# Three-layer recurrent scan followed by masked attention with a conditioning key

A Trainium2 kernel in raw Bass, and a series of changes to it. Each change is traced through the code, then its result is given.

The kernel first runs a chunked scan with one gated layer and two tanh layers, whose results are added into `X`, and then computes attention over `X` one batch at a time. `attention_batch` works through 16 units, one for each head group and query chunk of 128 rows. The tensor engine makes scores in banks 0 to 3, transposes probabilities through banks 4 and 5, makes the q, k, v and image products in bank 6 and weighs the values in bank 7. The vector engine adds masks, takes maxima and normalises; the scalar engine does the exponentials and evacuates transposes; GpSimd builds `q_alone` and refills the masked columns of `probs`, a ring of three slots. Each engine runs its own unrolled program, and counted semaphores such as `turned`, `turn_kept`, `scores_done` and `maxima_ready` order them.

## The inputs

The reference program's inputs, by name, type and shape:

~~~text
x: float32 [8, 512, 512]
cond_1024: float32 [8, 512]
mask_Bx1x1xS_ff0: float32 [8, 1, 1, 512]
L0_cond_w_W: float32 [1024, 1024]
L0_cond_w_b: float32 [1024]
L0_cond_wx_W: float32 [512, 512]
L0_cond_wx_b: float32 [512]
L0_cond_wh_W: float32 [512, 512]
L0_cond_wh_b: float32 [512]
L1_cond_Wx: float32 [512, 512]
L1_cond_Wh: float32 [512, 512]
L1_cond_b: float32 [512]
L2_cond_Wx: float32 [512, 512]
L2_cond_Wh: float32 [512, 512]
L2_cond_b: float32 [512]
L3_cond_c_attn_w: float32 [512, 1536]
L3_cond_c_attn_b: float32 [1536]
L3_cond_c_proj_w: float32 [512, 512]
L3_cond_c_proj_b: float32 [512]
L3_cond_uk_w: float32 [512, 512]
L3_cond_uk_b: float32 [512]
L3_cond_uv_w: float32 [512, 512]
L3_cond_uv_b: float32 [512]
~~~

## The kernel

This version passes the check below. Parts that the changes do not touch are left out, as marked.

~~~python
from contextlib import ExitStack
import concourse.bass as bass
from concourse import mybir
F32 = mybir.dt.float32
ALU = mybir.AluOpType
ACT = mybir.ActivationFunctionType
AX = mybir.AxisListType
P = 128
B, T, D = 8, 512, 512
KC = D // P
CH = 16
NCH = T // CH
N = CH * B
ROUNDS = NCH + 4
G0 = 3 * KC
XW = G0 + KC
SLOTS = 2
BIAS_ROWS = [("w_b", 8), ("wh_b", 4), ("wx_b", 4), ("b1", 4), ("b2", 4),
             ("qkv_b", 12), ("proj_b", 4), ("uk_b", 4), ("uv_b", 4)]
BIAS_AT = {}
_at = 0
for _name, _n in BIAS_ROWS:
    BIAS_AT[_name] = _at
    _at += _n
NBIAS = _at
# ... lines 26 to 53 left out
def clear_signals(nc, mem):
    nc.all_engine_barrier(sems_to_clear=mem.sem_range)
def scan_rounds(nc, mem, sems, first, times):
    plans = [plan(first), plan(first + 1)]
    steps = [(u, t) for u in range(2) for t in range(CH)]
    S = len(steps)
# ... lines 60 to 66 left out
def scan_block(nc, mem, sems, plans, steps, S, first, i):
    s = sems
    X, stage, h0, h12, xw0, xw12 = mem.X, mem.stage, mem.h0, mem.h12, mem.xw0, mem.xw12
    def counts(per_step):
        out = [0]
        for u, t in steps:
            out.append(out[-1] + per_step(u, t))
        return out
# ... lines 75 to 92 left out
    def before(u, t):
        return (u, t - 1) if t else (1 - u, CH - 1)
    with nc.Block(no_gpsimd_drain=True) as block:
        @block.tensor
        def _(pe):
            def main0(n, u, t):
                if n0[n]:
                    pe.wait_ge(s.h0_new, n0[n])
                us, ts = before(u, t)
                for k in range(KC):
                    for j in range(KC):
                        mm = pe.matmul(mem.ps0[32 * j:32 * j + B, 0:G0 // KC * P],
                                       h0[:, us, k, ts, :], mem.wh0[:, k, j, :],
                                       start=(k == 0), stop=(k == KC - 1))
                mm.then_inc(s.main0_done, 1)
            def main12(n, u, t, ks):
                if n12[n] and ks[0] == 0:
                    pe.wait_ge(s.h12_new, n12[n])
                us, ts = before(u, t)
                for k in ks:
                    for l in plans[u]["scan12"]:
                        for j in range(2):
                            at = 32 * (2 * l + j)
                            mm = pe.matmul(mem.ps12[at:at + B, 0:2 * P],
                                           h12[:, us, l, k, ts, :],
                                           mem.wh12[:, l, k, 2 * P * j:2 * P * (j + 1)],
                                           start=(k == 0), stop=(k == KC - 1))
                if ks[-1] == KC - 1:
                    mm.then_inc(s.main12_done, 1)
            fill = 0
            for n, (u, t) in enumerate(steps):
                p = plans[u]
                if p["scan0"]:
                    main0(n, u, t)
                if p["scan12"]:
                    main12(n, u, t, (0, 1))
                if p["scan0"]:
                    pe.wait_ge(s.rows0_copied, n0[n] + 1)
                    for g in range(G0 // KC):
                        mm = pe.transpose(mem.tp0[:, g * P:(g + 1) * P],
                                          mem.rows0[:, g * P:(g + 1) * P], mem.ident[:, :])
                    mm.then_inc(s.turned0, 1)
                if p["scan12"]:
                    main12(n, u, t, (2, 3))
                for layer, g in p["fills"][t]:
                    pe.wait_ge(s.chunk_op, staged[u, layer])
                    if fill >= 2:
                        pe.wait_ge(s.fill_kept, fill - 1)
                    w = mem.wx[layer]
                    for k in range(KC):
                        mm = pe.matmul(mem.fillps[fill % 2][:, 0:N], w[:, k, g * P:(g + 1) * P],
                                       stage[layer][:, k, :], start=(k == 0), stop=(k == KC - 1))
                    mm.then_inc(s.fill_done, 1)
                    fill += 1
                if p["scan12"]:
                    pe.wait_ge(s.rows12_copied, n12[n] + 1)
                    for g in range(2):
                        mm = pe.transpose(mem.tp12[:, g * P:(g + 1) * P],
                                          mem.rows12[:, g * P:(g + 1) * P], mem.ident[:, :])
                    mm.then_inc(s.turned12, 1)
        @block.scalar
        def _(act):
            def tanh12(n, u, t):
                act.wait_ge(s.pre12, n12[n] + 1)
                ls = plans[u]["scan12"]
                l0, l1 = 2 * ls[0], 2 * ls[-1] + 2
                nc.scalar.activation(
                    h12[:, u, :, :, t, :].rearrange("p l (j g) b -> p g (l j) b", g=2)[:, :, l0:l1, :],
                    mem.sum12[:, :, l0:l1, :], ACT.Tanh).then_inc(s.h12_new, 1)
            for n, (u, t) in enumerate(steps):
                p = plans[u]
                if n:
                    v, w = steps[n - 1]
                    if plans[v]["scan12"]:
                        tanh12(n - 1, v, w)
                if n == CH and p["scan12"] and nchunk[CH]:
                    act.wait_ge(s.chunk_op, nchunk[CH])
                if p["scan0"]:
                    act.wait_ge(s.main0_done, n0[n] + 1)
                    nc.scalar.copy(mem.rows0[:, :], mem.ps0[:, 0:G0 // KC * P]).then_inc(s.rows0_copied, 1)
                    act.wait_ge(s.pre0, n0[n] + 1)
                    nc.scalar.activation(mem.gates0[:, :, :], mem.pre0[:, 0:2 * KC, :],
                                         ACT.Sigmoid).then_inc(s.gates0, 1)
                    act.wait_ge(s.memory0, n0[n] + 1)
                    nc.scalar.activation(mem.tanh0[:, :, :], mem.mem0[:, :, :],
                                         ACT.Tanh).then_inc(s.tanh0, 1)
                if p["scan12"]:
                    act.wait_ge(s.main12_done, n12[n] + 1)
                    nc.scalar.copy(mem.rows12[:, :], mem.ps12[:, 0:2 * P]).then_inc(s.rows12_copied, 1)
            u, t = steps[-1]
            if plans[u]["scan12"]:
                tanh12(S - 1, u, t)
        @block.vector
        def _(dve):
# ... lines 187 to 196 left out
            def keep_fills(u, t):
                for layer, g in plans[u]["fills"][t]:
# ... lines 199 to 207 left out
                    nc.vector.tensor_scalar(
                        dst, mem.fillps[(kept[0] - 1) % 2][:, 0:N].rearrange("p (t b) -> p t b", b=B),
                        mem.biasT[:, bias:bias + 1], None, ALU.add).then_inc(s.fill_kept, 1)
            for n, (u, t) in enumerate(steps):
                p = plans[u]
# ... lines 213 to 243 left out
        def _(pool):
            def x_chunk(c):
                if i is None:
                    return X[:, :, :, c * CH:(c + 1) * CH]
                return X[:, :, :, bass.ds(i * (2 * CH) + c * CH, CH)]
            done = 0
            for n, (u, t) in enumerate(steps):
                p = plans[u]
                for kind, layer, c in p["chunk_ops"][t]:
                    if kind == "stage":
                        if done:
                            pool.wait_ge(s.chunk_op, done)
                        if u and (0, layer) in last_fill:
                            pool.wait_ge(s.fill_done, last_fill[0, layer])
                        nc.gpsimd.tensor_copy(
                            stage[layer][:, :, :].rearrange("p k (t b) -> p k b t", b=B),
                            x_chunk(c)).then_inc(s.chunk_op, 1)
                    else:
                        if u:
                            if layer == 0:
                                pool.wait_ge(s.h0_new, n0[CH])
                            else:
                                pool.wait_ge(s.h12_new, n12[CH])
                        ring = h0[:, 1 - u, :, :, :] if layer == 0 else h12[:, 1 - u, layer - 1, :, :, :]
                        nc.gpsimd.tensor_tensor(x_chunk(c), x_chunk(c),
                                                ring.rearrange("p k t b -> p k b t"),
                                                ALU.add).then_inc(s.chunk_op, 1)
                    done += 1
                if p["scan0"]:
                    us, ts = before(u, t)
                    if n0[n]:
                        pool.wait_ge(s.h0_new, n0[n])
                    pool.wait_ge(s.gates0, n0[n] + 1)
                    nc.gpsimd.tensor_scalar(mem.keep0[:, :, :], mem.gates0[:, KC:2 * KC, :],
                                            -1.0, 1.0, ALU.mult, ALU.add).then_inc(s.blend0, 1)
                    nc.gpsimd.tensor_tensor(mem.held0[:, :, :], mem.gates0[:, KC:2 * KC, :],
                                            h0[:, us, :, ts, :], ALU.mult).then_inc(s.blend0, 1)
def add_last_chunk(nc, mem):
    with nc.Block(no_gpsimd_drain=True) as block:
        @block.gpsimd
        def _(pool):
            last = mem.X[:, :, :, T - CH:T]
            nc.gpsimd.tensor_tensor(last, last,
                                    mem.h12[:, (NCH - 1) % 2, 1, :, :, :].rearrange("p k t b -> p k b t"), ALU.add)
def setup(nc, mem, sems, a):
    s = sems
    NT = T // P
# ... lines 291 to 304 left out
    XR = 4
    with nc.Block(no_gpsimd_drain=True) as block:
        @block.sync
        def _(sp):
            sp.dma_start(mem.cond_rows[0:B, :], a["cond"]).then_inc(s.small_in, 16)
            for name, n in BIAS_ROWS:
                at = BIAS_AT[name]
                sp.dma_start(mem.bias_rows[at:at + n, :],
                             a[names[name]].rearrange("(r c) -> r c", c=P)).then_inc(s.small_in, 16)
            for q, (b, tc) in enumerate(tiles):
                if q >= XR:
                    sp.wait_ge(s.x_turned, q - XR + 1)
                sp.dma_start(mem.xrows[:, q % XR, :],
                             a["x"][b, tc * P:(tc + 1) * P, :]).then_inc(s.x_in[q % XR], 16)
        @block.scalar
        def _(act):
            for dst, src in loads:
                act.dma_start(dst, src).then_inc(s.weights_in, 16)
            for q, (b, tc) in enumerate(tiles):
                if q % 2:
                    act.wait_ge(s.x_turned, q + 1)
                    nc.scalar.copy(mem.X[:, :, b, tc * P:(tc + 1) * P],
                                   mem.xps[q % 2][:, :].rearrange("p (k t) -> p k t", k=KC)).then_inc(s.x_kept1, 1)
            act.wait_ge(s.weights_in, 16 * len(loads))
        @block.gpsimd
        def _(pool):
            nc.gpsimd.memset(mem.ident[:, :], 0.0).then_inc(s.ident, 1)
            pool.wait_ge(s.ident, 1)
            nc.gpsimd.affine_select(out=mem.ident[:, :], in_=mem.ident[:, :], compare_op=ALU.not_equal,
                                    fill=1.0, base=0, pattern=[[-1, P]],
                                    channel_multiplier=1).then_inc(s.ident, 1)
            nc.gpsimd.memset(mem.xw0[:, :, G0 - KC:G0, :, :], 0.0).then_inc(s.zeroed, 1)
            pool.wait_ge(s.x_kept0, len(tiles) // 2)
            pool.wait_ge(s.x_kept1, len(tiles) // 2)
            nc.gpsimd.tensor_copy(mem.stage[0][:, :, :].rearrange("p k (t b) -> p k b t", b=B),
                                  mem.X[:, :, :, 0:CH]).then_inc(s.chunk_op, 1)
        @block.tensor
        def _(pe):
            pe.wait_ge(s.ident, 2)
            pe.wait_ge(s.small_in, 16 * (1 + len(BIAS_ROWS)))
            for k in range(KC):
                pe.transpose(mem.fillps[0][:, B * k:B * (k + 1)],
                             mem.cond_rows[0:B, k * P:(k + 1) * P], mem.ident[0:B, 0:B])
            pe.transpose(mem.fillps[1][:, 0:NBIAS], mem.bias_rows[0:NBIAS, :],
                         mem.ident[0:NBIAS, 0:NBIAS]).then_inc(s.small_turned, 1)
            for q in range(len(tiles)):
                pe.wait_ge(s.x_in[q % XR], 16 * (q // XR + 1))
                if q >= 2:
                    pe.wait_ge(s.x_kept0 if q % 2 == 0 else s.x_kept1, q // 2)
                for k in range(KC):
                    mm = pe.transpose(mem.xps[q % 2][:, k * P:(k + 1) * P],
                                      mem.xrows[:, q % XR, k * P:(k + 1) * P], mem.ident[:, :])
                mm.then_inc(s.x_turned, 1)
            pe.wait_ge(s.weights_in, 16 * len(loads))
            pe.wait_ge(s.chunk_op, 1)
            pe.wait_ge(s.small_kept, 1)
            for f, (layer, g) in enumerate(fills_of(-1)):
                if f >= 2:
                    pe.wait_ge(s.fill_kept, f - 1)
                for k in range(KC):
                    mm = pe.matmul(mem.fillps[f % 2][:, 0:N], mem.wx[0][:, k, g * P:(g + 1) * P],
                                   mem.stage[0][:, k, :], start=(k == 0), stop=(k == KC - 1))
                mm.then_inc(s.fill_done, 1)
        @block.vector
        def _(dve):
            nc.vector.memset(mem.ps0[:, :], 0.0)
            nc.vector.memset(mem.ps12[:, :], 0.0)
            dve.wait_ge(s.small_turned, 1)
            nc.vector.tensor_copy(mem.biasT[:, :], mem.fillps[1][:, 0:NBIAS]).then_inc(s.bias_kept, 1)
            cond = mem.fillps[0][:, 0:B * KC].rearrange("p (k b) -> p k b", b=B)
            nc.vector.tensor_copy(mem.h0[:, 1, :, CH - 1, :], cond)
            nc.vector.tensor_copy(mem.h12[:, 1, 0, :, CH - 1, :], cond)
            nc.vector.tensor_copy(mem.h12[:, 1, 1, :, CH - 1, :], cond)
            nc.vector.tensor_copy(mem.condT[:, :, :], cond).then_inc(s.small_kept, 1)
            dve.wait_ge(s.bias_kept, 1)
            dve.wait_ge(s.zeroed, 1)
            for slot in range(SLOTS):
                for g in range(KC):
                    at = BIAS_AT["wh_b"] + g
                    addend = mem.xw0[:, slot, G0 - KC + g, :, :]
                    nc.vector.tensor_scalar(addend, addend, mem.biasT[:, at:at + 1], None, ALU.add)
            for q, (b, tc) in enumerate(tiles):
                if q % 2 == 0:
                    dve.wait_ge(s.x_turned, q + 1)
                    nc.vector.tensor_copy(mem.X[:, :, b, tc * P:(tc + 1) * P],
                                          mem.xps[q % 2][:, :].rearrange("p (k t) -> p k t", k=KC)).then_inc(s.x_kept0, 1)
            for f, (layer, g) in enumerate(fills_of(-1)):
                dve.wait_ge(s.fill_done, f + 1)
                at = g if g < 2 * KC else g + KC
                bias = BIAS_AT["w_b"] + g if g < 2 * KC else BIAS_AT["wx_b"] + g - 2 * KC
                nc.vector.tensor_scalar(mem.xw0[:, 0, at, :, :],
                                        mem.fillps[f % 2][:, 0:N].rearrange("p (t b) -> p t b", b=B),
                                        mem.biasT[:, bias:bias + 1], None, ALU.add).then_inc(s.fill_kept, 1)
HG = 4
HPG = 4
HD = P // HPG
QC = T // P
UNITS = HG * QC
RING = 3
LAG = 2
TURNS = HPG + 1
MASK_OUT = -10000.0
FAR_DOWN = -1.0e30
LOWEST = -3.0e38
TRI = [0, P, 3 * P, 6 * P, 10 * P]
def attention_setup(nc, mem, sems, a):
    s = sems
    uk_rows, uv_rows = mem.probsT[:, 0, :, :], mem.probsT[:, 1, :, :]
    ukT, uvT = mem.probsT[:, 2, :, :], mem.probsT[:, 3, :, :]
    turns = [(rows, dst, o, k) for rows, dst in ((uk_rows, ukT), (uv_rows, uvT)) for k in range(KC) for o in range(KC)]
    NTURN = len(turns) // KC
    with nc.Block(no_gpsimd_drain=True) as block:
        @block.sync
        def _(sp):
            sp.dma_start(uk_rows, a["uk_w"].rearrange("(o p) n -> p o n", p=P)).then_inc(s.image_in, 16)
            sp.dma_start(uv_rows, a["uv_w"].rearrange("(o p) n -> p o n", p=P)).then_inc(s.image_in, 16)
            sp.dma_start(mem.row_biases[0:1, 0, :],
                         a["qkv_b"][2 * D:3 * D].rearrange("(o n) -> o n", o=1)).then_inc(s.small_in, 16)
            sp.dma_start(mem.row_biases[0:1, 1, :],
                         a["proj_b"].rearrange("(o n) -> o n", o=1)).then_inc(s.small_in, 16)
            sp.dma_start(mem.w_qkv[:, :, :], a["qkv_w"].rearrange("(k p) n -> p k n", p=P)).then_inc(s.weights_in, 16)
            sp.dma_start(mem.w_proj[:, :, :], a["proj_w"].rearrange("(k p) n -> p k n", p=P)).then_inc(s.weights_in, 16)
            sp.wait_ge(s.weights_in, 32)
        @block.gpsimd
        def _(pool):
            nc.gpsimd.memset(mem.ones[:, :], 1.0).then_inc(s.ident, 1)
            nc.gpsimd.memset(mem.drop_masked[:, :], 0.0).then_inc(s.zeroed, 1)
            nc.gpsimd.memset(mem.drop_kept[:, :], LOWEST).then_inc(s.zeroed, 1)
            pool.wait_ge(s.zeroed, 2)
            nc.gpsimd.affine_select(out=mem.drop_masked[:, :], in_=mem.drop_masked[:, :],
                                    compare_op=ALU.is_ge, fill=FAR_DOWN, base=0,
                                    pattern=[[-1, P]], channel_multiplier=1).then_inc(s.zeroed, 1)
            nc.gpsimd.affine_select(out=mem.drop_kept[:, :], in_=mem.drop_kept[:, :],
                                    compare_op=ALU.is_ge, fill=0.0, base=0,
                                    pattern=[[-1, P]], channel_multiplier=1).then_inc(s.zeroed, 1)
            nc.gpsimd.memset(mem.k_image[:, :, :, :], 0.0).then_inc(s.image_zero, 1)
            nc.gpsimd.memset(mem.v_image[:, :, :, :], 0.0).then_inc(s.image_zero, 1)
        @block.tensor
        def _(pe):
            pe.wait_ge(s.ident, 1)
            pe.wait_ge(s.small_in, 32)
            for q in range(2):
                mm = pe.matmul(mem.banks[q][:, :], mem.ones[0:1, :], mem.row_biases[0:1, q, :],
                               start=True, stop=True)
            mm.then_inc(s.rows_made, 1)
            pe.wait_ge(s.image_in, 32)
            for q in range(NTURN):
                if q >= 2:
                    pe.wait_ge(s.turn_kept, q - 1)
                for r in range(KC):
                    rows, dst, o, k = turns[q * KC + r]
                    mm = pe.transpose(mem.banks[2 + q % 2][:, o * P:(o + 1) * P],
                                      rows[:, o, k * P:(k + 1) * P], mem.ident[:, :])
                mm.then_inc(s.turned, 1)
            pe.wait_ge(s.turn_kept, NTURN)
            for q, wT in enumerate((ukT, uvT)):
                for o in range(KC):
                    for k in range(KC):
                        mm = pe.matmul(mem.banks[4 + q][:, B * o:B * (o + 1)],
                                       wT[:, k, o * P:(o + 1) * P], mem.condT[:, k, :],
                                       start=(k == 0), stop=(k == KC - 1))
            mm.then_inc(s.image_made, 1)
        @block.vector
        def _(dve):
            nc.vector.memset(mem.head_rows[:, :], 0.0).then_inc(s.head_zero, 1)
            dve.wait_ge(s.head_zero, 1)
            for g in range(HPG):
                nc.vector.memset(mem.head_rows[HD * g:HD * (g + 1), g:g + 1], 1.0)
            dve.wait_ge(s.rows_made, 1)
            for q in range(2):
                nc.vector.tensor_copy(mem.bias_tiles[:, q, :], mem.banks[q][:, :])
            for q in range(NTURN):
                dve.wait_ge(s.turned, q + 1)
                _, dst, _, k = turns[q * KC]
                nc.vector.tensor_copy(dst[:, k, :], mem.banks[2 + q % 2][:, :]).then_inc(s.turn_kept, 1)
            dve.wait_ge(s.image_made, 1)
            dve.wait_ge(s.image_zero, 2)
            for q, (dst, name) in enumerate(((mem.k_image, "uk_b"), (mem.v_image, "uv_b"))):
                for hg in range(HG):
                    for g in range(HPG):
                        rows = slice(HD * g, HD * (g + 1))
                        col = BIAS_AT[name] + hg
                        nc.vector.tensor_scalar(dst[rows, :, hg, g], mem.banks[4 + q][rows, B * hg:B * (hg + 1)],
                                                mem.biasT[rows, col:col + 1], None, ALU.add)
            at = BIAS_AT["qkv_b"]
            nc.vector.tensor_scalar(mem.q_bias[:, :], mem.biasT[:, at:at + HG], HD ** -0.5, None, ALU.mult)
def attention_batch(nc, mem, sems, a, out, b):
    s = sems
    units = [(hg, qc) for hg in range(HG) for qc in range(QC)]
    at_start = [("k", 0), ("q", 0), ("image", 0)]
    at_step = {i: [] for i in range(UNITS)}
    for qc in range(QC):
        at_step[qc].append(("v", qc))
    for hg in range(1, HG):
        at_step[QC * hg - 3].append(("k", hg))
        at_step[QC * hg - 1].append(("q", hg))
    ahead = {i: [("image", units[i][0])] if i and units[i][1] == 0 else [] for i in range(UNITS)}
    place = {}
    for job in at_start + [job for i in range(UNITS) for job in ahead[i] + at_step[i]]:
        place[job] = len(place)
    def group_ended(i):
        v = i - LAG
        return units[v][0] if 0 <= v < UNITS and units[v][1] == QC - 1 else None
    with nc.Block(no_gpsimd_drain=True) as block:
        @block.sync
        def _(sp):
            sp.dma_start(mem.mask_row[0:1, :], a["mask"][bass.ds(b, 1), :]).then_inc(s.small_in, 16)
            for tc in range(QC):
                sp.wait_ge(s.out_rows, tc + 1)
                sp.dma_start(out[bass.ds(b, 1), tc * P:(tc + 1) * P, :].rearrange("o t n -> (o t) n"),
                             mem.out_rows[:, tc % 2, :]).then_inc(s.out_sent[tc % 2], 16)
            sp.wait_ge(s.out_sent[0], 16 * QC // 2)
            sp.wait_ge(s.out_sent[1], 16 * QC // 2)
        @block.tensor
        def _(pe):
            def product(kind, c):
                bank = mem.banks[6]
                n = place[kind, c]
                if n:
                    pe.wait_ge(s.product_kept, n)
                if kind == "image":
                    for qc in range(QC):
                        mm = pe.matmul(bank[:, HPG * qc:HPG * (qc + 1)],
                                       mem.qT[:, qc * P:(qc + 1) * P], mem.k_image_b[:, c, :],
                                       start=True, stop=True)
                elif kind == "v":
                    for k in range(KC):
                        mm = pe.matmul(bank[:, :], mem.xT[:, k, c * P:(c + 1) * P],
                                       mem.w_qkv[:, k, 2 * D:3 * D], start=(k == 0), stop=(k == KC - 1))
                else:
                    at = (0 if kind == "q" else D) + c * P
                    for k in range(KC):
                        mm = pe.matmul(bank[:, :], mem.w_qkv[:, k, at:at + P], mem.xT[:, k, :],
                                       start=(k == 0), stop=(k == KC - 1))
                mm.then_inc(s.product_done, 1)
            def scores(i):
                hg, qc = units[i]
                n = P * (qc + 1)
                pe.wait_ge(s.queries_alone, i + 1)
                for g in range(HPG):
                    if i:
                        pe.wait_ge(s.scores_read, HPG * (i - 1) + g + 1)
                    pe.matmul(mem.banks[g][:, 0:n], mem.q_alone[:, i % 2, g, :],
                              mem.kT[:, hg % 2, 0:n], start=True, stop=True).then_inc(s.scores_done, 1)
            def turn(v):
                for g in range(TURNS):
                    q = TURNS * v + g
                    if q >= 2:
                        pe.wait_ge(s.turn_kept, q - 1)
                    bank = mem.banks[4 + q % 2]
                    if g < HPG:
                        pe.wait_ge(s.probs_ready, HPG * v + g + 1)
                        for kc in range(QC):
                            mm = pe.transpose(bank[:, kc * P:(kc + 1) * P],
                                              mem.probs[:, v % RING, g, kc * P:(kc + 1) * P], mem.ident[:, :])
                    else:
                        mm = pe.transpose(bank[0:HPG, 0:P], mem.probs[:, v % RING, :, T], mem.ident[:, :])
                    mm.then_inc(s.turned, 1)
            def weigh(hg):
                pe.wait_ge(s.turn_kept, TURNS * QC * (hg + 1))
                if hg == 0:
                    pe.wait_ge(s.product_kept, place["v", QC - 1] + 1)
                else:
                    pe.wait_ge(s.weighed_kept, hg)
                pe.matmul(mem.banks[7][:, :], mem.v_image_T[0:HPG, hg, :], mem.probs_image[0:HPG, :],
                          start=True, stop=False, skip_group_check=True)
                for kc in range(QC):
                    for g in range(HPG):
                        at = HD * (HPG * hg + g)
                        mm = pe.matmul(mem.banks[7][HD * g:HD * (g + 1), :], mem.v[:, kc, at:at + HD],
                                       mem.probsT[:, g, kc, :], start=False, stop=(kc == QC - 1),
                                       skip_group_check=True)
                mm.then_inc(s.weighed, 1)
            pe.wait_ge(s.small_in, 16)
            pe.matmul(mem.banks[7][:, :], mem.ones[0:1, :], mem.mask_row[0:1, :],
                      start=True, stop=True).then_inc(s.rows_made, 1)
            pe.wait_ge(s.image_b, 2)
            for hg in range(HG):
                mm = pe.transpose(mem.banks[5][0:HPG, hg * P:(hg + 1) * P], mem.v_image_b[:, hg, :], mem.ident[:, :])
            mm.then_inc(s.image_made, 1)
            pe.wait_ge(s.x_in_place, 1)
            for job in at_start:
                product(*job)
            pe.wait_ge(s.addends_ready, 1)
            pe.wait_ge(s.image_kept, 1)
            for i in range(UNITS + LAG):
                if i >= LAG:
                    turn(i - LAG)
                if i < UNITS:
                    for job in ahead[i]:
                        product(*job)
                    scores(i)
                if group_ended(i) is not None:
                    weigh(group_ended(i))
                if i < UNITS:
                    for job in at_step[i]:
                        product(*job)
            pe.wait_ge(s.weighed_kept, HG)
            for tc in range(QC):
                for k in range(KC):
                    pe.matmul(mem.banks[tc][:, :], mem.attnT[:, k, tc * P:(tc + 1) * P],
                              mem.w_proj[:, k, :], start=(k == 0), stop=False, skip_group_check=True)
                for k in range(KC):
                    mm = pe.matmul(mem.banks[tc][:, k * P:(k + 1) * P], mem.xT[:, k, tc * P:(tc + 1) * P],
                                   mem.ident[:, :], start=False, stop=(k == KC - 1), skip_group_check=True)
                mm.then_inc(s.projected, 1)
        @block.scalar
        def _(act):
            def exps(i):
                if REFILLS[i]:
                    act.wait_ge(s.refilled, REFILLS[i])
                act.wait_ge(s.maxima_ready, i + 1)
                for g in range(HPG):
                    row = mem.probs[:, i % RING, g, :]
                    nc.scalar.activation(row, row, ACT.Exp, bias=mem.neg_max[:, i % RING, g:g + 1],
                                         accum_out=mem.sums[:, i % RING, g:g + 1]).then_inc(s.exps_done, 1)
            def keep_turn(v):
                hg, qc = units[v]
                if qc == 0 and hg:
                    act.wait_ge(s.weighed, hg)
                for g in range(TURNS):
                    q = TURNS * v + g
                    act.wait_ge(s.turned, q + 1)
                    bank = mem.banks[4 + q % 2]
                    if g < HPG:
                        nc.scalar.copy(mem.probsT[:, g, :, qc * P:(qc + 1) * P],
                                       bank[:, :].rearrange("p (k q) -> p k q", k=QC)).then_inc(s.turn_kept, 1)
                    else:
                        nc.scalar.copy(mem.probs_image[0:HPG, qc * P:(qc + 1) * P],
                                       bank[0:HPG, 0:P]).then_inc(s.turn_kept, 1)
            for i in range(UNITS + LAG):
                if i >= LAG:
                    keep_turn(i - LAG)
                if 1 <= i <= UNITS:
                    exps(i - 1)
        @block.vector
        def _(dve):
            def keep(kind, c):
                dve.wait_ge(s.product_done, place[kind, c] + 1)
                bank = mem.banks[6]
                if kind == "k":
                    col = BIAS_AT["qkv_b"] + HG + c
                    ins = nc.vector.tensor_scalar(mem.kT[:, c % 2, :], bank[:, :], mem.biasT[:, col:col + 1],
                                                  None, ALU.add)
                elif kind == "q":
                    if c:
                        dve.wait_ge(s.queries_alone, QC * c)
                    ins = nc.vector.tensor_scalar(mem.qT[:, :], bank[:, :], HD ** -0.5,
                                                  mem.q_bias[:, c:c + 1], ALU.mult, ALU.add)
                elif kind == "v":
                    ins = nc.vector.tensor_tensor(mem.v[:, c, :], bank[:, :], mem.bias_tiles[:, 0, :], ALU.add)
                else:
                    ins = nc.vector.tensor_copy(mem.image_scores[:, c % 2, :], bank[:, 0:HPG * QC])
                ins.then_inc(s.product_kept, 1)
            def scores_of(i):
                hg, qc = units[i]
                n = P * (qc + 1)
                slot = i % RING
                if i >= RING:
                    dve.wait_ge(s.turned, TURNS * (i - RING + 1))
                for g in range(HPG):
                    dve.wait_ge(s.scores_done, HPG * i + g + 1)
                    nc.vector.tensor_tensor_reduce(
                        out=mem.probs[:, slot, g, 0:n], in0=mem.banks[g][:, 0:n],
                        in1=mem.addends[:, TRI[qc]:TRI[qc] + n], scale=1.0, scalar=LOWEST,
                        op0=ALU.add, op1=ALU.max,
                        accum_out=mem.maxima[:, slot, g:g + 1]).then_inc(s.scores_read, 1)
                dve.wait_ge(s.scores_read, HPG * (i + 1))
                diag = mem.probs[:, slot, :, qc * P:n]
                nc.vector.tensor_tensor(diag, diag, mem.replacing[:, qc, :].unsqueeze(1).to_broadcast([P, HPG, P]), ALU.max)
                dve.wait_ge(s.product_kept, place["image", hg] + 1)
                image = mem.image_scores[:, hg % 2, HPG * qc:HPG * (qc + 1)]
                nc.vector.tensor_copy(mem.probs[:, slot, :, T], image)
                nc.vector.scalar_tensor_tensor(out=mem.top[:, :], in0=mem.maxima[:, slot, :],
                                               scalar=mem.masked_max[:, 0:1], in1=image,
                                               op0=ALU.max, op1=ALU.max).then_inc(s.top, 1)
                dve.wait_ge(s.top, i + 1)
                nc.vector.tensor_scalar(mem.neg_max[:, slot, :], mem.top[:, :], -1.0, None,
                                        ALU.mult).then_inc(s.maxima_ready, 1)
            def normalise(i):
                slot = i % RING
# ... lines 686 to 688 left out
                for g in range(HPG):
                    row = mem.probs[:, slot, g, :]
                    nc.vector.tensor_scalar(row, row, mem.scales[:, slot, g:g + 1], None,
                                            ALU.mult).then_inc(s.probs_ready, 1)
            nc.vector.tensor_copy(mem.xT[:, :, :], mem.X[:, :, bass.ds(b, 1), :].rearrange("p k o t -> p k (o t)")).then_inc(s.x_in_place, 1)
            dve.wait_ge(s.rows_made, 1)
            nc.vector.tensor_copy(mem.mask_all[:, :], mem.banks[7][:, :]).then_inc(s.mask_made, 1)
            nc.vector.tensor_scalar(mem.masked_all[:, :], mem.banks[7][:, :], MASK_OUT, None,
                                    ALU.add).then_inc(s.mask_made, 1)
            dve.wait_ge(s.mask_made, 2)
            nc.vector.tensor_reduce(mem.masked_max[:, :], mem.masked_all[:, :], AX.X, ALU.max)
            for qc in range(QC):
                at, n = TRI[qc], P * qc
                if qc:
                    nc.vector.tensor_copy(mem.addends[:, at:at + n], mem.mask_all[:, 0:n])
                nc.vector.tensor_tensor(mem.addends[:, at + n:at + n + P], mem.mask_all[:, n:n + P],
                                        mem.drop_masked[:, :], ALU.add)
                ins = nc.vector.tensor_tensor(mem.replacing[:, qc, :], mem.masked_all[:, n:n + P],
                                              mem.drop_kept[:, :], ALU.add)
            ins.then_inc(s.addends_ready, 1)
            dve.wait_ge(s.image_made, 1)
            nc.vector.tensor_copy(mem.v_image_T[0:HPG, :, :], mem.banks[5][0:HPG, :].rearrange("p (h c) -> p h c", h=HG)).then_inc(s.image_kept, 1)
            dve.wait_ge(s.addends_ready, 1)
            for job in at_start:
                keep(*job)
            for i in range(UNITS + LAG + 2):
                if i < UNITS:
                    for job in ahead[i]:
                        keep(*job)
                    scores_of(i)
                if 1 <= i <= UNITS:
                    normalise(i - 1)
                if i < UNITS:
                    for job in at_step[i]:
                        keep(*job)
                hg = group_ended(i - 1) if i else None
                if hg is not None:
                    dve.wait_ge(s.weighed, hg + 1)
                    nc.vector.tensor_copy(mem.attnT[:, hg, :], mem.banks[7][:, :]).then_inc(s.weighed_kept, 1)
            for tc in range(QC):
                dve.wait_ge(s.projected, tc + 1)
                if tc >= 2:
                    dve.wait_ge(s.out_sent[tc % 2], 16)
                nc.vector.tensor_tensor(mem.out_rows[:, tc % 2, :], mem.banks[tc][:, :],
                                        mem.bias_tiles[:, 1, :], ALU.add).then_inc(s.out_rows, 1)
        @block.gpsimd
        def _(pool):
            nc.gpsimd.tensor_copy(mem.k_image_b[:, :, :], mem.k_image[:, bass.ds(b, 1), :, :].rearrange("p o h g -> p (o h) g")).then_inc(s.image_b, 1)
            nc.gpsimd.tensor_copy(mem.v_image_b[:, :, :], mem.v_image[:, bass.ds(b, 1), :, :].rearrange("p o h g -> p (o h) g")).then_inc(s.image_b, 1)
            def queries_alone(i):
                hg, qc = units[i]
                pool.wait_ge(s.product_kept, place["q", hg] + 1)
                if i >= 2:
                    pool.wait_ge(s.scores_done, HPG * (i - 1))
                nc.gpsimd.tensor_tensor(mem.q_alone[:, i % 2, :, :],
                                        mem.qT[:, qc * P:(qc + 1) * P].unsqueeze(1).to_broadcast([P, HPG, P]),
                                        mem.head_rows[:, :].unsqueeze(2).to_broadcast([P, HPG, P]),
                                        ALU.mult).then_inc(s.queries_alone, 1)
            queries_alone(0)
            pool.wait_ge(s.mask_made, 2)
            for i, (hg, qc) in enumerate(units):
                if i + 1 < UNITS:
                    queries_alone(i + 1)
                n = P * (qc + 1)
                if n == T:
                    continue
                if i >= RING:
                    pool.wait_ge(s.turned, TURNS * (i - RING + 1))
                nc.gpsimd.tensor_copy(mem.probs[:, i % RING, :, n:T],
                                      mem.masked_all[:, n:T].unsqueeze(1).to_broadcast([P, HPG, T - n])).then_inc(s.refilled, 1)
REFILLS = [hg * (QC - 1) + min(qc + 1, QC - 1) for hg in range(HG) for qc in range(QC)]
class Signals:
    def __init__(self, sem):
        self.all = []
        def new(name):
            self.all.append(sem(name))
            return self.all[-1]
        self.small_in = new("small_in")
        self.weights_in = new("weights_in")
        self.small_turned = new("small_turned")
        self.small_kept = new("small_kept")
        self.bias_kept = new("bias_kept")
        self.zeroed = new("zeroed")
        self.ident = new("ident")
        self.x_turned = new("x_turned")
        self.x_kept0 = new("x_kept0")
        self.x_kept1 = new("x_kept1")
        self.h0_new = new("h0_new")
        self.h12_new = new("h12_new")
        self.main0_done = new("main0_done")
        self.main12_done = new("main12_done")
        self.rows0_copied = new("rows0_copied")
        self.rows12_copied = new("rows12_copied")
        self.turned0 = new("turned0")
        self.turned12 = new("turned12")
        self.pre0 = new("pre0")
        self.pre12 = new("pre12")
        self.gates0 = new("gates0")
        self.gated0 = new("gated0")
# ... lines 788 to 801 left out
        self.image_kept = new("image_kept")
        self.queries_alone = new("queries_alone")
        self.head_zero = new("head_zero")
        self.x_in_place = new("x_in_place")
        self.mask_made = new("mask_made")
        self.addends_ready = new("addends_ready")
        self.product_done = new("product_done")
        self.product_kept = new("product_kept")
        self.scores_done = new("scores_done")
        self.scores_read = new("scores_read")
        self.top = new("top")
        self.maxima_ready = new("maxima_ready")
        self.refilled = new("refilled")
        self.exps_done = new("exps_done")
# ... lines 816 to 823 left out
def build(nc, a, out):
    mem = Mem()
    with ExitStack() as ctx:
        def sb(stack, name, shape):
            return stack.enter_context(nc.sbuf_tensor(name, shape, F32))
        def bank(name):
            return ctx.enter_context(nc.psum_tensor(name, [P, 512], F32))
        sems = Signals(lambda name: ctx.enter_context(nc.semaphore(name)))
# ... lines 832 to 917 left out
_INPUTS = {"x": "x", "cond": "cond_1024", "mask": "mask_Bx1x1xS_ff0",
# ... lines 919 to 924 left out
def kernel(**inputs):
# ... lines 926 to 931 left out
    for short, name in _INPUTS.items():
        v = _np.ascontiguousarray(inputs[name])
        arrays[f"in_{name}_dram"] = v
        args[short] = nc.dram_tensor(f"in_{name}_dram", v.shape, _mybir.dt.from_np(v.dtype), kind="ExternalInput").ap()
    args["mask"] = args["mask"].rearrange("b o1 o2 t -> (b o1 o2) t")
    out = nc.dram_tensor("out_0_dram", (8, 512, 512), _mybir.dt.float32, kind="ExternalOutput").ap()
# ... lines 938 to 941 left out
~~~

## The check

Each version is built for the chip and then run in the instruction-level simulator with its race detector on. The run must end, and the outputs must be finite and agree with the reference within bounds. A version can fail by a data race (a PSUM bank conflict among them), a semaphore race, a deadlock, NaN or inf, wrong values, a read of memory that it has not written, or a refusal by the build. The simulator fills memory that was never written with NaN and refuses most reads of bytes that still belong to an earlier tile.

## Change 1, to the kernel above

~~~diff
--- before.py
+++ after.py
@@ -427,6 +427,7 @@
             sp.wait_ge(s.weights_in, 32)
         @block.gpsimd
         def _(pool):
+            nc.gpsimd.memset(mem.q_alone[:, :, :, :], 0.0)
             nc.gpsimd.memset(mem.ones[:, :], 1.0).then_inc(s.ident, 1)
             nc.gpsimd.memset(mem.drop_masked[:, :], 0.0).then_inc(s.zeroed, 1)
             nc.gpsimd.memset(mem.drop_kept[:, :], LOWEST).then_inc(s.zeroed, 1)
@@ -588,17 +589,16 @@
             pe.wait_ge(s.addends_ready, 1)
             pe.wait_ge(s.image_kept, 1)
             for i in range(UNITS + LAG):
-                if i >= LAG:
-                    turn(i - LAG)
                 if i < UNITS:
                     for job in ahead[i]:
                         product(*job)
                     scores(i)
+                    for job in at_step[i]:
+                        product(*job)
+                if i >= LAG:
+                    turn(i - LAG)
                 if group_ended(i) is not None:
                     weigh(group_ended(i))
-                if i < UNITS:
-                    for job in at_step[i]:
-                        product(*job)
             pe.wait_ge(s.weighed_kept, HG)
             for tc in range(QC):
                 for k in range(KC):
@@ -633,10 +633,10 @@
                         nc.scalar.copy(mem.probs_image[0:HPG, qc * P:(qc + 1) * P],
                                        bank[0:HPG, 0:P]).then_inc(s.turn_kept, 1)
             for i in range(UNITS + LAG):
+                if i < UNITS:
+                    exps(i)
                 if i >= LAG:
                     keep_turn(i - LAG)
-                if 1 <= i <= UNITS:
-                    exps(i - 1)
         @block.vector
         def _(dve):
             def keep(kind, c):
@@ -747,8 +747,8 @@
             queries_alone(0)
             pool.wait_ge(s.mask_made, 2)
             for i, (hg, qc) in enumerate(units):
-                if i + 1 < UNITS:
-                    queries_alone(i + 1)
+                if i:
+                    queries_alone(i)
                 n = P * (qc + 1)
                 if n == T:
                     continue
~~~

The change zeroes `q_alone` in `attention_setup`, issues `scores(i)` and the step's products before `turn(i - LAG)`, puts `exps(i)` before `keep_turn(i - LAG)`, and makes `queries_alone(i)` in its own turn. Two things are to be checked: whether the waits of `exps(i)` can be met without `keep_turn(i - LAG)`, and whether the memset of `q_alone` is ordered before `queries_alone` writes it.

`exps(i)` waits for `refilled` at `REFILLS[i]` and `maxima_ready` at `i + 1`. `scores_of(i)` raises the latter and waits for `turned` at `TURNS * (i - RING + 1)`, which covers units up to i - 3; the refill of unit i waits for the same count. `turn(i - 3)` and `keep_turn(i - 3)` both stand in iteration i - 1 of their engines. `scores(i)` is issued ahead of `turn(i - LAG)`. `queries_alone(i)` needs the q product and `scores_done` at 4(i - 1), and the refill before it needs turns only through unit i - 4. Nothing that `exps(i)` awaits lies behind `keep_turn(i - 2)`.

The memset and `queries_alone` both run on GpSimd over all 128 partitions. The Trainium skill's page "GPSIMD Engine Reference" states that core k serves partitions 16k to 16k+15 of every instruction and starts the next one after finishing its own share. Each element is therefore written by the same core both times, and what orders the two writes is the `all_engine_barrier` of `clear_signals`, which `build` calls between `attention_setup` and the first `attention_batch`. `queries_alone` also overwrites its whole slot, so no zero from the memset reaches `scores`.

Verdict: it passes the check.

Result: the version passed the check.

## Change 2, on top of change 1

~~~diff
--- before.py
+++ after.py
@@ -427,7 +427,6 @@
             sp.wait_ge(s.weights_in, 32)
         @block.gpsimd
         def _(pool):
-            nc.gpsimd.memset(mem.q_alone[:, :, :, :], 0.0)
             nc.gpsimd.memset(mem.ones[:, :], 1.0).then_inc(s.ident, 1)
             nc.gpsimd.memset(mem.drop_masked[:, :], 0.0).then_inc(s.zeroed, 1)
             nc.gpsimd.memset(mem.drop_kept[:, :], LOWEST).then_inc(s.zeroed, 1)
~~~

The change removes the gpsimd memset that fills `q_alone` with zeros at the start of the pool block in `attention_setup`. Two things are to be checked: whether `queries_alone` writes every element of each `q_alone` slot before `scores` reads that slot, and whether the counts awaited on `ident` and `zeroed` are still reached by the memsets that remain.

`queries_alone(i)` writes `mem.q_alone[:, i % 2, :, :]` from two operands broadcast to `[P, HPG, P]`, which is 128 partitions by 4 by 128 elements, the full slot. The zeros for the other heads come from the product with `head_rows`, which the vector engine clears and sets to 1.0 in slices of 32 rows. The call before the loop and `if i:` inside it give 16 calls, each with one increment. `scores(i)` places `pe.wait_ge(s.queries_alone, i + 1)` ahead of its four matmuls on `mem.q_alone[:, i % 2, g, :]`. Within a batch a slot is rewritten only after `scores_done` reaches `HPG * (i - 1)`, which covers unit i - 2, its previous reader. No element is read before its own write.

The removed line carries no `then_inc`. The memset of `ones` still raises `ident` to the 1 that the tensor engine awaits. The memsets of `drop_masked` and `drop_kept` still raise `zeroed` to the 2 that `pool.wait_ge(s.zeroed, 2)` needs, and `image_zero` still gets its two. Every count stays the same.

Verdict: it passes the check.

Result: the version passed the check.

## Change 3, to the kernel above

~~~diff
--- before.py
+++ after.py
@@ -588,17 +588,16 @@
             pe.wait_ge(s.addends_ready, 1)
             pe.wait_ge(s.image_kept, 1)
             for i in range(UNITS + LAG):
-                if i >= LAG:
-                    turn(i - LAG)
                 if i < UNITS:
                     for job in ahead[i]:
                         product(*job)
                     scores(i)
+                    for job in at_step[i]:
+                        product(*job)
+                if i >= LAG:
+                    turn(i - LAG)
                 if group_ended(i) is not None:
                     weigh(group_ended(i))
-                if i < UNITS:
-                    for job in at_step[i]:
-                        product(*job)
             pe.wait_ge(s.weighed_kept, HG)
             for tc in range(QC):
                 for k in range(KC):
@@ -633,10 +632,10 @@
                         nc.scalar.copy(mem.probs_image[0:HPG, qc * P:(qc + 1) * P],
                                        bank[0:HPG, 0:P]).then_inc(s.turn_kept, 1)
             for i in range(UNITS + LAG):
+                if i < UNITS:
+                    exps(i)
                 if i >= LAG:
                     keep_turn(i - LAG)
-                if 1 <= i <= UNITS:
-                    exps(i - 1)
         @block.vector
         def _(dve):
             def keep(kind, c):
~~~

The change issues `scores(i)` and the step's products before `turn(i - LAG)` on the tensor engine, and `exps(i)` before `keep_turn(i - LAG)` on the scalar engine. Two things are to be checked: whether `scores(i)` and `exps(i)` can finish without `turn_kept` from `keep_turn(i - LAG)`, and whether `queries_alone(i + 1)`, issued ahead of the refill, waits on nothing that needs that `refilled` count.

`scores(i)` waits for `queries_alone` at `i + 1` and for `scores_read` up to 4i, which `scores_of(i - 1)` raises. The products of the step wait for `product_kept`. `exps(i)` waits for `maxima_ready` at `i + 1`; behind it `scores_of(i)` wants `turned` at 5(i - 2), so turns up to unit i - 3. `turn(i - 3)` and `keep_turn(i - 3)` both belong to iteration i - 1. `scores(i)` now precedes `turn(i - 2)` on the tensor queue, so both calls finish with `keep_turn(i - 2)` still to come.

`queries_alone(i + 1)` waits for `scores_done` at 4i, which `scores(i - 1)` completes, and for the q product of its group. The last `turn` ahead of `scores(i - 1)` is `turn(i - 4)`, and a `weigh` behind it needs no later one; the `keep_turn` of that unit follows `exps(i - 2)`; the refills for that were issued in earlier Pool iterations. A new q product is needed only when i + 1 is 4, 8 or 12. Unit i then has n = 512, `if n == T` skips its refill, and `REFILLS[i]` equals `REFILLS[i - 1]`. No wait leads back to the refill behind it.

Verdict: it passes the check.

Result: the version passed the check.
